# A change to a kernel

A Trainium2 kernel in Tile for eight cores. Each change is traced through the code before it is run; then its result is given, and at the end why.

## The inputs

From the reference program:

~~~python
kernel_name = 'mk_xattn_seq_d1_seqx_r2_40f633'
~~~

The reference program's inputs, by name, type and shape, before any split over the cores:

~~~text
x: bfloat16 [2, 2048, 640]
ctx_2048: bfloat16 [2, 154, 1024]
fside_S_0: bfloat16 [2048]
L0_xattn_W_q: bfloat16 [640, 640]
L0_xattn_W_k: bfloat16 [1024, 640]
L0_xattn_W_v: bfloat16 [1024, 640]
L0_xattn_W_k_ip: bfloat16 [1024, 640]
L0_xattn_W_v_ip: bfloat16 [1024, 640]
L0_xattn_W_out: bfloat16 [640, 640]
L0_xattn_b_out: bfloat16 [640]
~~~

## The kernel

This version passes the check below.

~~~python
from concourse import mybir
import concourse.bass as bass
from concourse.libnrt import PhysicalAddress, get_dma_mask_from_physical, logical_to_physical_core_id
F32 = mybir.dt.float32
BF = mybir.dt.bfloat16
AF = mybir.ActivationFunctionType
ALU = mybir.AluOpType
AX = mybir.AxisListType
ET = mybir.EngineType
EPS2 = 1e-24
LNS = 2.0 ** 20
SCALE = 32 ** -0.5
GROUPS = [list(range(8))]
QUARTER = ("core_b", "hbm")
def input_shard_spec():
    return {
        "x": ("core_a", QUARTER, None),
        "ctx_2048": ("core_a", None, None),
        "fside_S_0": (QUARTER,),
        "L0_xattn_W_k": (None, QUARTER),
        "L0_xattn_W_v": (None, QUARTER),
        "L0_xattn_W_k_ip": (None, QUARTER),
        "L0_xattn_W_v_ip": (None, QUARTER),
    }
def _phys(arm, rank):
    base = arm.logical - arm.logical % 8
    return logical_to_physical_core_id(base + rank, arm.node_id_4, trn_type="TRN2")
def kernel(tc, ins, outs):
    nc = tc.nc
    out = outs[0]
    x = ins["x"].rearrange("b s c -> (b s) c").rearrange("(p k) c -> p k c", k=4)
    ctx = ins["ctx_2048"].rearrange("b t e -> (b t) e")
    out_t = out.rearrange("b s c -> (b s) c").rearrange("(r p k) c -> p r k c", p=128, k=4)
    with (
        tc.sbuf_pool(name="const", bufs=1) as cp,
        tc.sbuf_pool(name="work", bufs=2) as wp,
        tc.sbuf_pool(name="emp", bufs=7) as ep,
        tc.psum_pool(name="psc", bufs=2) as psc,
        tc.psum_pool(name="pgm", bufs=2) as pgm,
        tc.psum_pool(name="pgl", bufs=1) as pgl,
        tc.psum_pool(name="pvz", bufs=1) as pvz,
        tc.psum_pool(name="pmi", bufs=1) as pmi,
        tc.manual_schedule(engines={ET.PE, ET.Activation, ET.DVE, ET.Pool, ET.SP}),
    ):
        def ct(shape, dt, name):
            return cp.tile(shape, dt, name=name)
        V, A, T, P = nc.vector, nc.scalar, nc.tensor, nc.gpsimd
        ctxm = ct([128, 1024], BF, "ctxm")
        ctxl = ct([26, 1024], BF, "ctxl")
        wk, wv, wki, wvi = (ct([128, 8, 160], BF, n) for n in ("wk", "wv", "wki", "wvi"))
        wq = ct([128, 5, 640], BF, "wq")
        wout = ct([128, 5, 640], BF, "wout")
        xs = ct([128, 4, 640], BF, "xs")
        bias = ct([128, 640], BF, "bias")
        mask = ct([128, 4], BF, "mask")
        nc.sync.dma_start(out=ctxm[:], in_=ctx[0:128, :])
        nc.scalar.dma_start(out=ctxl[:], in_=ctx[128:154, :])
        for t, n in ((wk, "L0_xattn_W_k"), (wv, "L0_xattn_W_v"), (wki, "L0_xattn_W_k_ip"), (wvi, "L0_xattn_W_v_ip")):
            nc.sync.dma_start(out=t[:], in_=ins[n].rearrange("(p k) c -> p k c", k=8))
        nc.sync.dma_start(out=xs[:], in_=x)
        nc.sync.dma_start(out=wq[:], in_=ins["L0_xattn_W_q"].rearrange("(p k) c -> p k c", k=5))
        nc.sync.dma_start(out=mask[:], in_=ins["fside_S_0"].rearrange("(p k) -> p k", k=4))
        wo = ins["L0_xattn_W_out"].rearrange("(j g d) c -> j d g c", j=4, g=5)
        for j in range(4):
            nc.sync.dma_start(out=wout[32 * j:32 * j + 32], in_=wo[j])
        nc.sync.dma_start(out=bias[:], in_=ins["L0_xattn_b_out"][:].partition_broadcast(128))
        warm = ct([128, 512], BF, "warm")
        V.memset(warm[:], 0.0)
        ident = ct([128, 128], BF, "ident")
        P.memset(ident[:], 0.0)
        P.affine_select(out=ident[:], in_=ident[:], compare_op=ALU.not_equal, fill=1.0,
                        base=0, pattern=[[-1, 128]], channel_multiplier=1)
        ones = ct([128, 1], BF, "ones")
        kz = ct([128, 5, 4, 128], BF, "kz")
        kbd = ct([128, 5, 128], BF, "kbd")
        kip = ct([128, 5, 16], BF, "kip")
        vipt = ct([128, 480], BF, "vipt")
        gbd = ct([128, 128], BF, "gbd")
        bdv = ct([128, 5, 148], BF, "bdv")
        g2ml = ct([128, 32], BF, "g2ml")
        bdone = ct([128, 4], BF, "bdone")
        vmm = ct([128, 4, 5, 37], BF, "vmm")
        V.memset(ones[:], 1.0)
        for t in (kbd, kip, vipt, gbd, g2ml, bdone):
            V.memset(t[:], 0.0)
        for j in range(4):
            V.memset(bdone[32 * j:32 * j + 32, j:j + 1], 1.0)
        P.memset(bdv[:], 0.0)
        P.memset(vmm[:, :, :, 36:37], 1.0)
        for j in range(4):
            P.memset(bdv[32 * j:32 * j + 22, :, 37 * j + 36:37 * j + 37], 1.0)
        P.memset(kz[:], 0.0)
        A.preload_act_table_set("natural_log_exp_and_others")
        pw = psc.tile([128, 512], F32, name="sc")
        for _ in range(8):
            T.matmul(pw[:], lhsT=warm[:, 0:128], rhs=warm[:], start=True, stop=True)
        ctxT = ct([128, 8, 154], BF, "ctxT")
        for hf in range(2):
            pt = pgm.tile([128, 4, 154], BF, name="gm")
            for k4 in range(4):
                k = hf * 4 + k4
                T.transpose(pt[:, k4, 0:128], ctxm[:, k::8], ident[:])
                T.transpose(pt[:, k4, 128:154], ctxl[:, k::8], ident[0:26, 0:26])
            if hf == 0:
                V.tensor_copy(ctxT[:, 0:4, :], pt[:])
            else:
                A.copy(ctxT[:, 4:8, :], pt[:])
        junk = ct([26, 1024], BF, "junk")
        ssq = ct([26, 1], F32, "ssq")
        A.activation(junk[:], ctxl[:], AF.Square, accum_out=ssq[:])
        V.tensor_scalar(ssq[:], ssq[:], EPS2, None, ALU.max)
        rip = ct([26, 1], F32, "rip")
        A.activation(rip[:], ssq[:], AF.Ln, scale=LNS)
        A.activation(rip[:], rip[:], AF.Exp, scale=-0.5)
        rsel = ct([26, 4], BF, "rsel")
        V.tensor_scalar(rsel[:], ident[0:26, 22:26], rip[:], LNS ** 0.5, ALU.mult, ALU.mult)
        sel = ct([26, 4, 32], BF, "sel")
        V.memset(sel[:], 0.0)
        V.tensor_copy(sel[0:22, :, 0:22], ident[0:22, 0:22].unsqueeze(1).to_broadcast([22, 4, 22]))
        kts = ct([32, 5, 158], BF, "kts")
        vms = ct([128, 160], BF, "vms")
        vls = ct([22, 160], BF, "vls")
        pk = pvz.tile([128, 158], F32, name="vza")
        pk5 = pvz.tile([32, 158], F32, name="vzb")
        for dst, c0, c1 in ((pk, 0, 128), (pk5, 128, 160)):
            for k in range(8):
                T.matmul(dst[:, 0:150], lhsT=wk[:, k, c0:c1], rhs=ctxT[:, k, 0:150], start=k == 0, stop=k == 7)
        pv = psc.tile([128, 160], F32, name="sc")
        pvl = psc.tile([22, 160], F32, name="sc")
        for k in range(8):
            T.matmul(pv[:], lhsT=ctxT[:, k, 0:128], rhs=wv[:, k, :], start=k == 0, stop=k == 7)
        A.copy(vms[:], pv[:])
        for k in range(8):
            T.matmul(pvl[:], lhsT=ctxT[:, k, 128:150], rhs=wv[:, k, :], start=k == 0, stop=k == 7)
        V.tensor_copy(vls[:], pvl[:])
        pg = pgm.tile([128, 150], F32, name="gm")
        for k in range(8):
            T.matmul(pg[:], lhsT=ctxT[:, k, 0:128], rhs=ctxT[:, k, 0:150], start=k == 0, stop=k == 7)
        gmm = ct([128, 128], BF, "gmm")
        A.copy(gmm[:], pg[:, 0:128])
        A.mul(g2ml[:, 0:22], pg[:, 128:150], 2.0)
        for w, lo in ((wki, 150), (wvi, 154)):
            for dst, c0, c1 in ((pk, 0, 128), (pk5, 128, 160)):
                for k in range(8):
                    T.matmul(dst[:, lo:lo + 4], lhsT=w[:, k, c0:c1], rhs=ctxT[:, k, 150:154], start=k == 0, stop=k == 7)
        for g in range(4):
            (V.tensor_copy if g % 2 else A.copy)(kts[:, g, :], pk[32 * g:32 * g + 32, :])
        V.tensor_copy(kts[:, 4, :], pk5[:])
        kT = ct([128, 5, 158], BF, "kT")
        vm4 = ct([128, 4, 160], BF, "vm4")
        vl4 = ct([128, 160], BF, "vl4")
        recv = [ct([128, 8, 640], BF, f"recv{i}") for i in range(4)]
        mine = [ct([128, 640], BF, f"mine{i}") for i in range(4)]
        with tc.collective(replica_groups=GROUPS, shared_outs=[kT[:], vm4[:], vl4[:], *[r[:] for r in recv]], sems=5) as cc:
            for arm in tc.SwitchCoreId([ET.Pool]):
                r = arm.logical % 8
                b, q = r // 4, r % 4
                me = _phys(arm, r)
                taken = 0
                transfers = []
                for q2 in range(4):
                    to = _phys(arm, b * 4 + q2)
                    pa = PhysicalAddress.from_phys(to, node_id=arm.node_id_4)
                    free = get_dma_mask_from_physical(me, to) & ~taken
                    es = [e for e in range(16) if free >> e & 1][:4]
                    assert len(es) == 4
                    m = sum(1 << e for e in es)
                    taken |= m
                    def D(ap):
                        return bass.Dst(ap, rid=pa.rid, pnc=pa.pnc, write_sem=cc.sems[4].sem)
                    transfers.append(bass.RemoteDMATransfer(
                        dma_engine_mask=m,
                        pieces=[([kts[:]], [D(kT[32 * q:32 * q + 32])]),
                                ([vms[:]], [D(vm4[:, q, :])]),
                                ([vls[:]], [D(vl4[32 * q:32 * q + 22, :])])],
                    ))
                cc.remote_dma_fused(transfers)
            cc.wait_inc(cc.sems[4], 16, acquire=[kT[:], vm4[:], vl4[:]])
            pgx = pgm.tile([26, 154], F32, name="gm")
            for k in range(8):
                T.matmul(pgx[:], lhsT=ctxT[:, k, 128:154], rhs=ctxT[:, k, 0:154], start=k == 0, stop=k == 7)
            gx = ct([26, 154], BF, "gx")
            V.tensor_copy(gx[:], pgx[:])
            xT = ct([128, 5, 512], BF, "xT")
            def xtr(k):
                pt = psc.tile([128, 512], BF, name="sc")
                for st in range(4):
                    T.transpose(pt[:, st * 128:(st + 1) * 128], xs[:, st, k::5], ident[:])
                (V.tensor_copy if k % 2 == 0 else A.copy)(xT[:, k, :], pt[:])
            xtr(0)
            xtr(1)
            pmm = pmi.tile([128, 4], F32, name="mi")
            T.matmul(pmm[:], lhsT=gx[:, 0:128], rhs=rsel[:], start=True, stop=True)
            V.tensor_copy(vmm[:].rearrange("p a b c -> p (a b) c")[:, :, 32:36], pmm[:].unsqueeze(1).to_broadcast([128, 20, 4]))
            xtr(2)
            pl = pmi.tile([22, 4], F32, name="mi")
            T.matmul(pl[:], lhsT=gx[:, 128:150], rhs=rsel[:], start=True, stop=True)
            gls = ct([26, 26], BF, "gls")
            V.memset(gls[:], 0.0)
            V.tensor_copy(gls[0:22, 0:22], gx[0:22, 128:150])
            V.tensor_copy(gls[0:22, 22:26], pl[:])
            xtr(3)
            xtr(4)
            pr = pmi.tile([128, 26], F32, name="mi")
            T.matmul(pr[:], lhsT=sel[:].rearrange("p a b -> p (a b)"), rhs=gls[:], start=True, stop=True)
            for j in range(4):
                R = slice(32 * j, 32 * j + 32)
                V.tensor_copy(gbd[R, 32 * j:32 * j + 22], pr[R, 0:22])
                V.tensor_copy(bdv[R, :, 37 * j + 32:37 * j + 36], pr[R, 22:26].unsqueeze(1).to_broadcast([32, 5, 4]))
            wqp = ct([128, 5, 5, 128], BF, "wqp")
            for k in range(5):
                (P if k in (1, 3) else V).tensor_copy(
                    wqp[:, k].rearrange("p g (j d) -> p g j d", d=32),
                    wq[:, k, :].rearrange("p (j g d) -> p g j d", j=4, g=5))
            qT = ct([128, 5, 512], BF, "qT")
            def qproj(g):
                pq = pgm.tile([128, 512], F32, name="gm")
                for k in (0, 2, 4, 1, 3):
                    T.matmul(pq[:], lhsT=wqp[:, k, g, :], rhs=xT[:, k, :], start=k == 0, stop=k == 3)
                A.copy(qT[:, g, :], pq[:])
            qproj(0)
            maskf = ct([128, 4], F32, "maskf")
            V.tensor_copy(maskf[:], mask[:])
            P.tensor_copy(vmm[:].rearrange("p a b c -> p (a b) c")[:, :, 0:32],
                          vm4[:].rearrange("p q c -> p (q c)").rearrange("p (h d) -> p h d", d=32))
            for j in range(4):
                R = slice(32 * j, 32 * j + 32)
                RL = slice(32 * j, 32 * j + 22)
                V.tensor_copy(kbd[R, :, 32 * j:32 * j + 22], kT[R, :, 128:150])
                V.tensor_copy(kz[R, :, j, :], kT[R, :, 0:128])
                P.tensor_copy(bdv[RL, :, 37 * j:37 * j + 32], vl4[RL, :].rearrange("p (g d) -> p g d", d=32))
            for j in range(4):
                R = slice(32 * j, 32 * j + 32)
                V.tensor_copy(kip[R, :, 4 * j:4 * j + 4], kT[R, :, 150:154])
                V.tensor_copy(vipt[R].rearrange("p (g c) -> p g c", c=96)[:, :, 4 * j:4 * j + 4], kT[R, :, 154:158])
            for g in range(1, 5):
                qproj(g)
            xb = ct([128, 4, 640], F32, "xb")
            for st in range(4):
                P.tensor_tensor(xb[:, st, :], xs[:, st, :], bias[:], ALU.add)
            us = ct([80, 640], BF, "us")
            def build_us(hf):
                C = slice(320 * hf, 320 * hf + 320)
                pu = pmi.tile([80, 320], F32, name="mi")
                for g in range(5):
                    T.matmul(pu[:], lhsT=vipt[:, 80 * g:80 * g + 80], rhs=wout[:, g, C], start=g == 0, stop=g == 4)
                V.tensor_copy(us[:, C], pu[:])
            st_ = [dict() for _ in range(4)]
            rows = lambda i: slice(128 * i, 128 * i + 128)
            flat = lambda t: t.rearrange("p a b -> p (a b)")
            def sc_left(i):
                S = st_[i]
                S["eL"] = eL = wp.tile([128, 5, 128], BF, name="eL")
                sc = psc.tile([128, 512], F32, name="sc")
                for g in range(4):
                    T.matmul(sc[:, 128 * g:128 * g + 128], lhsT=kbd[:, g, :], rhs=qT[:, g, rows(i)], start=True, stop=True)
                A.activation(flat(eL[:, 0:4, :]), sc[:], AF.Exp, scale=SCALE)
                sc = psc.tile([128, 512], F32, name="sc")
                T.matmul(sc[:, 0:128], lhsT=kbd[:, 4, :], rhs=qT[:, 4, rows(i)], start=True, stop=True)
                A.activation(eL[:, 4, :], sc[:, 0:128], AF.Exp, scale=SCALE)
            def sc_main(i, g):
                sc = psc.tile([128, 512], F32, name="sc")
                for j in range(4):
                    T.matmul(sc[:, 128 * j:128 * j + 128], lhsT=kz[:, g, j, :], rhs=qT[:, g, rows(i)], start=True, stop=True)
                st_[i]["em", g] = em = ep.tile([128, 4, 128], BF, name="em")
                A.activation(flat(em[:]), sc[:], AF.Exp, scale=SCALE)
            def vz_of(i, g):
                S = st_[i]
                return (S["vza"], g) if g < 3 else (S["vzb"], g - 3)
            def g_main(i, g):
                S = st_[i]
                if g == 0:
                    S["vza"] = pvz.tile([128, 492], F32, name="vza")
                if g == 3:
                    S["vzb"] = pvz.tile([128, 476], F32, name="vzb")
                em = S["em", g]
                gm = pgm.tile([128, 512], F32, name="gm")
                T.matmul(gm[:], lhsT=gmm[:], rhs=flat(em[:]), start=True, stop=True)
                S["pd", g] = pd = ep.tile([128, 4, 128], BF, name="pd")
                V.tensor_tensor(flat(pd[:]), gm[:], flat(em[:]), ALU.mult)
                vz, gg = vz_of(i, g)
                ao = 444 if g < 3 else 296
                v = vz[:, 148 * gg:148 * gg + 148]
                T.matmul(v, lhsT=S["eL"][:, g, :], rhs=bdv[:, g, :], start=gg == 0, stop=False, skip_group_check=True)
                for j in range(4):
                    T.matmul(v[:, 37 * j:37 * j + 37], lhsT=em[:, j, :], rhs=vmm[:, j, g, :], start=False, stop=True, skip_group_check=True)
                T.matmul(vz[:, ao + 16 * gg:ao + 16 * gg + 16], lhsT=qT[:, g, rows(i)], rhs=kip[:, g, :], start=False, stop=True, skip_group_check=True)
            def g_left(i, g):
                S = st_[i]
                if g == 0:
                    S["gl"] = pgl.tile([128, 4, 128], F32, name="gl")
                tgt = S["gl"][:, g, :] if g < 4 else S["vzb"][:, 348:476]
                for j in range(4):
                    T.matmul(tgt[32 * j:32 * j + 32, :], lhsT=g2ml[:], rhs=S["em", g][:, j, :], start=g == 0, stop=False, skip_group_check=True)
            def g_finish(i):
                S = st_[i]
                eL = S["eL"]
                T.matmul(S["vzb"][:, 348:476], lhsT=gbd[:], rhs=eL[:, 4, :], start=False, stop=True, skip_group_check=True)
                T.matmul(flat(S["gl"][:]), lhsT=gbd[:], rhs=flat(eL[:, 0:4, :]), start=False, stop=True, skip_group_check=True)
                S["pL"] = pL = wp.tile([128, 5, 128], BF, name="pL")
                V.tensor_tensor(pL[:, 4, :], S["vzb"][:, 348:476], eL[:, 4, :], ALU.mult)
                V.tensor_tensor(pL[:, 0:4, :], S["gl"][:], eL[:, 0:4, :], ALU.mult)
            def s_main(i, g):
                s4 = st_[i]["vzb"][:, 328 + 4 * g:332 + 4 * g]
                pd = st_[i]["pd", g]
                for j in range(4):
                    T.matmul(s4[:, j:j + 1], lhsT=pd[:, j, :], rhs=ones[:], start=False, stop=False, skip_group_check=True)
            def s_left(i):
                for g in range(5):
                    s4 = st_[i]["vzb"][:, 328 + 4 * g:332 + 4 * g]
                    T.matmul(s4, lhsT=st_[i]["pL"][:, g, :], rhs=bdone[:], start=False, stop=True, skip_group_check=True)
            def norm(i, part):
                S = st_[i]
                if part == 0:
                    S["zr"] = wp.tile([128, 20], F32, name="zr")
                    S["sn"] = wp.tile([128, 20, 4], F32, name="sn")
                    S["at"] = wp.tile([128, 20, 32], BF, name="at")
                    S["asb"] = wp.tile([128, 12, 4], F32, name="asb")
                vz, h0, nh = ((S["vza"], 0, 12), (S["vzb"], 12, 8))[part]
                H = slice(h0, h0 + nh)
                t = vz[:, 0:37 * nh].rearrange("p (h c) -> p h c", c=37)
                zr = S["zr"]
                V.reciprocal(zr[:, H], t[:, :, 36])
                V.tensor_tensor(S["sn"][:, H, :], t[:, :, 32:36], zr[:, H].unsqueeze(2).to_broadcast([128, nh, 4]), ALU.mult)
                if part == 0:
                    A.copy(S["asb"][:], vz[:, 444:492].rearrange("p (h n) -> p h n", n=4))
                V.tensor_tensor(S["at"][:, H, :], t[:, :, 0:32], zr[:, H].unsqueeze(2).to_broadcast([128, nh, 32]), ALU.mult)
            def tail1(i):
                S = st_[i]
                n2 = wp.tile([128, 20], F32, name="n2")
                zr = S["zr"]
                V.tensor_tensor(n2[:], S["vzb"][:, 328:348], zr[:], ALU.mult)
                V.tensor_tensor(n2[:], n2[:], zr[:], ALU.mult)
                V.tensor_scalar(n2[:], n2[:], EPS2, None, ALU.max)
                S["rn"] = rn = wp.tile([128, 20], F32, name="rn")
                A.activation(n2[:], n2[:], AF.Ln, scale=LNS)
                A.activation(rn[:], n2[:], AF.Exp, scale=-0.5)
            def tail2(i):
                S = st_[i]
                S["f"] = f = wp.tile([128, 20, 4], F32, name="f")
                K = 2.0 * SCALE * LNS ** -0.5
                V.tensor_tensor(f[:], S["sn"][:], S["rn"][:].unsqueeze(2).to_broadcast([128, 20, 4]), ALU.mult)
                V.scalar_tensor_tensor(f[:, 12:20, :], S["vzb"][:, 296:328].rearrange("p (h n) -> p h n", n=4), K, f[:, 12:20, :], ALU.mult, ALU.add)
                V.scalar_tensor_tensor(f[:, 0:12, :], S["asb"][:], K, f[:, 0:12, :], ALU.mult, ALU.add)
                mx = wp.tile([128, 20], F32, name="mx")
                V.tensor_reduce(mx[:], f[:], axis=AX.X, op=ALU.max)
                V.tensor_tensor(f[:], f[:], mx[:].unsqueeze(2).to_broadcast([128, 20, 4]), ALU.subtract)
                S["pe"] = pe = wp.tile([128, 20, 4], F32, name="pe")
                A.activation(pe[:], f[:], AF.Exp, scale=0.5 * LNS ** 0.5)
            def tail3(i):
                S = st_[i]
                sm = wp.tile([128, 20], F32, name="sm")
                V.tensor_reduce(sm[:], S["pe"][:], axis=AX.X, op=ALU.add)
                V.reciprocal(sm[:], sm[:])
                S["pip"] = pip = wp.tile([128, 20, 4], BF, name="pip")
                V.scalar_tensor_tensor(pip[:], S["pe"][:], maskf[:, i:i + 1], sm[:].unsqueeze(2).to_broadcast([128, 20, 4]), ALU.mult, ALU.mult)
            def tr(i):
                S = st_[i]
                pt = pmi.tile([128, 6, 128], BF, name="mi")
                atf = flat(S["at"][:])
                for g in range(5):
                    T.transpose(pt[:, g, :], atf[:, 128 * g:128 * g + 128], ident[:])
                T.transpose(pt[0:80, 5, :], flat(S["pip"][:]), ident[:])
                S["aT"] = aT = wp.tile([128, 5, 128], BF, name="aT")
                S["pT"] = pT = wp.tile([80, 128], BF, name="pT")
                A.copy(aT[:], pt[:, 0:5, :])
                A.copy(pT[:], pt[0:80, 5, :])
            def outproj(i, hf):
                S = st_[i]
                C = slice(320 * hf, 320 * hf + 320)
                po = pmi.tile([128, 320], F32, name="mi")
                for g in range(5):
                    T.matmul(po[:], lhsT=S["aT"][:, g, :], rhs=wout[:, g, C], start=g == 0, stop=False)
                T.matmul(po[:], lhsT=S["pT"][:], rhs=us[:, C], start=False, stop=True)
                if i == 3:
                    V.tensor_tensor(mine[i][:, C], po[:], xb[:, i, C], ALU.add)
                else:
                    tmp = wp.tile([128, 320], F32, name="tmp")
                    A.copy(tmp[:], po[:])
                    P.tensor_tensor(mine[i][:, C], tmp[:], xb[:, i, C], ALU.add)
            def send(i):
                for arm in tc.SwitchCoreId([ET.Pool, ET.SP]):
                    r = arm.logical % 8
                    root = _phys(arm, 0)
                    masks = [get_dma_mask_from_physical(_phys(arm, q), root) for q in range(8)]
                    if r == 0:
                        nc.sync.dma_start(out=out_t[:, 0, i, :], in_=mine[i][:])
                        cc.wait_inc(cc.sems[i], sum(bin(m).count("1") for m in masks[1:]), acquire=[recv[i][:]])
                        nc.sync.dma_start(out=out_t[:, 1:8, i, :], in_=recv[i][:, 1:8, :])
                    else:
                        pa = PhysicalAddress.from_phys(root, node_id=arm.node_id_4)
                        cc.remote_dma(recv[i][:, r, :], mine[i][:], remote_sem=cc.sems[i], pid=pa.pnc,
                                      routing_id=pa.rid, dma_engine_mask=masks[r])
            sc_left(0)
            sc_main(0, 0)
            for i in range(4):
                p = i - 1
                for g in range(5):
                    if g < 4:
                        sc_main(i, g + 1)
                    elif i < 3:
                        sc_left(i + 1)
                        sc_main(i + 1, 0)
                    g_main(i, g)
                    if g == 0 and i:
                        s_main(p, 4)
                        s_left(p)
                        norm(p, 1)
                        tail1(p)
                    g_left(i, g)
                    if g >= 1 and g - 1 != 3:
                        pass
                    if i:
                        if g == 1:
                            tail2(p)
                        elif g == 2:
                            tail3(p)
                            tr(p)
                        elif g == 3:
                            outproj(p, 0)
                        elif g == 4:
                            outproj(p, 1)
                    elif g in (1, 2):
                        build_us(g - 1)
                    if g == 3:
                        s_main(i, 0)
                        s_main(i, 1)
                        s_main(i, 2)
                        norm(i, 0)
                g_finish(i)
                s_main(i, 3)
                if i == 3:
                    s_main(3, 4)
                    s_left(3)
                    norm(3, 1)
                    tail1(3)
                    tail2(3)
                    tail3(3)
                    tr(3)
                    outproj(3, 0)
                    outproj(3, 1)
                if i:
                    send(p)
            send(3)
~~~

## The check

Each version is built for the chip and then run in the instruction-level simulator with its race detector on. The run must end, and the outputs must be finite and agree with the reference within bounds. A version can fail by a data race, a semaphore race, a deadlock, NaN or inf, wrong values, a read of memory that it has not written, or a refusal by the build. The simulator fills memory that was never written with NaN and refuses most reads of bytes that still belong to an earlier tile. Tile gives a tile its slot at its first write; tiles of one tag take their slots in the order in which the code first writes them, while other ready work may be reordered; a deadlock over slots is found when the kernel is built. The race detector takes semaphore waits and drains, with what follows from them, as order. Queue order serves between TensorE's matmuls and transposes, except in the row-tile case below; on another engine it does not order a compute instruction's write after an earlier compute instruction's read, whatever the distance. It also counts as data races, when nothing orders them, two engines on one PSUM bank and 32-partition quadrant, reads included; two matmuls from different row tiles of one tiling mode into one bank and quadrant; and two Pool instructions in which different Q7 cores both read or both write the same 16 partitions, the cores being counted from each operand's start partition. A wait on an engine's compute instruction covers its earlier compute instructions. Most reads of SBUF or PSUM bytes last written under another tensor's name are refused, padding included.

## Change 1, to the kernel above

~~~diff
--- before.py
+++ after.py
@@ -10,6 +10,8 @@
 EPS2 = 1e-24
 LNS = 2.0 ** 20
 SCALE = 32 ** -0.5
+ZMAX = 1e15
+ZSPAN = 1e9
 GROUPS = [list(range(8))]
 QUARTER = ("core_b", "hbm")
 def input_shard_spec():
@@ -35,6 +37,7 @@
         tc.sbuf_pool(name="const", bufs=1) as cp,
         tc.sbuf_pool(name="work", bufs=2) as wp,
         tc.sbuf_pool(name="emp", bufs=7) as ep,
+        tc.sbuf_pool(name="exact", bufs=1) as fp,
         tc.psum_pool(name="psc", bufs=2) as psc,
         tc.psum_pool(name="pgm", bufs=2) as pgm,
         tc.psum_pool(name="pgl", bufs=1) as pgl,
@@ -272,11 +275,11 @@
                 if g == 0:
                     S["vza"] = pvz.tile([128, 492], F32, name="vza")
                 if g == 3:
-                    S["vzb"] = pvz.tile([128, 476], F32, name="vzb")
+                    S["vzb"] = pgm.tile([128, 476], F32, name="gm") if "vname" in S else pvz.tile([128, 476], F32, name="vzb")
                 em = S["em", g]
                 gm = pgm.tile([128, 512], F32, name="gm")
                 T.matmul(gm[:], lhsT=gmm[:], rhs=flat(em[:]), start=True, stop=True)
-                S["pd", g] = pd = ep.tile([128, 4, 128], BF, name="pd")
+                S["pd", g] = pd = fp.tile([128, 4, 128], BF, name=f"pd{g}") if "vname" in S else ep.tile([128, 4, 128], BF, name="pd")
                 V.tensor_tensor(flat(pd[:]), gm[:], flat(em[:]), ALU.mult)
                 vz, gg = vz_of(i, g)
                 ao = 444 if g < 3 else 296
@@ -312,6 +315,7 @@
             def norm(i, part):
                 S = st_[i]
                 if part == 0:
+                    S["w"] = wp.tile([128, 20], F32, name="w")
                     S["zr"] = wp.tile([128, 20], F32, name="zr")
                     S["sn"] = wp.tile([128, 20, 4], F32, name="sn")
                     S["at"] = wp.tile([128, 20, 32], BF, name="at")
@@ -321,10 +325,71 @@
                 t = vz[:, 0:37 * nh].rearrange("p (h c) -> p h c", c=37)
                 zr = S["zr"]
                 V.reciprocal(zr[:, H], t[:, :, 36])
+                V.scalar_tensor_tensor(S["w"][:, H], zr[:, H], ZSPAN, t[:, :, 36], ALU.mult, ALU.add)
                 V.tensor_tensor(S["sn"][:, H, :], t[:, :, 32:36], zr[:, H].unsqueeze(2).to_broadcast([128, nh, 4]), ALU.mult)
                 if part == 0:
                     A.copy(S["asb"][:], vz[:, 444:492].rearrange("p (h n) -> p h n", n=4))
                 V.tensor_tensor(S["at"][:, H, :], t[:, :, 0:32], zr[:, H].unsqueeze(2).to_broadcast([128, nh, 32]), ALU.mult)
+            def check(i):
+                S = st_[i]
+                w = S["w"]
+                V.tensor_scalar(w[:], w[:], ZMAX, None, ALU.is_le)
+                okc = wp.tile([128, 1], F32, name="okc")
+                V.tensor_reduce(okc[:], w[:], axis=AX.X, op=ALU.add)
+                S["okb"] = okb = wp.tile([128, 1], BF, name="okb")
+                V.tensor_copy(okb[:], okc[:])
+            def check2(i):
+                S = st_[i]
+                pc = pmi.tile([1, 1], F32, name="mi")
+                T.matmul(pc[:], lhsT=S["okb"][:], rhs=ones[:], start=True, stop=True)
+                S["cnt"] = cnt = cp.tile([1, 1], mybir.dt.int32, name=f"cnt{i}")
+                V.tensor_copy(cnt[:], pc[:])
+            def exact(i):
+                cnt = nc.values_load(st_[i]["cnt"][:], engines=(ET.PE, ET.Activation, ET.DVE, ET.Pool), min_val=0, max_val=2560)
+                with tc.If(cnt < 2560, preferred_fallthrough_block=False):
+                    S = st_[i] = {"vname": "gm"}
+                    S["eL"] = eL = fp.tile([128, 5, 128], BF, name="eL")
+                    for g in range(5):
+                        sm_ = psc.tile([128, 512], F32, name="sc")
+                        sl_ = psc.tile([128, 128], F32, name="sc")
+                        T.matmul(sm_[:], lhsT=qT[:, g, rows(i)], rhs=kz[:, g].rearrange("p a b -> p (a b)"), start=True, stop=True)
+                        T.matmul(sl_[:], lhsT=qT[:, g, rows(i)], rhs=kbd[:, g, :], start=True, stop=True)
+                        sm4 = sm_[:].rearrange("p (j t) -> p j t", j=4)
+                        sl4 = sl_[:].rearrange("p (j t) -> p j t", j=4)[:, :, 0:22]
+                        mx = fp.tile([128, 4, 2], F32, name="fmx")
+                        V.tensor_reduce(mx[:, :, 0], sm4, axis=AX.X, op=ALU.max)
+                        V.tensor_reduce(mx[:, :, 1], sl4, axis=AX.X, op=ALU.max)
+                        V.tensor_tensor(mx[:, :, 0], mx[:, :, 0], mx[:, :, 1], ALU.max)
+                        d = fp.tile([128, 4, 150], F32, name="fd")
+                        V.tensor_tensor(d[:, :, 0:128], sm4, mx[:, :, 0:1].to_broadcast([128, 4, 128]), ALU.subtract)
+                        V.tensor_tensor(d[:, :, 128:150], sl4, mx[:, :, 0:1].to_broadcast([128, 4, 22]), ALU.subtract)
+                        es = fp.tile([128, 4, 128], BF, name="fes")
+                        el = fp.tile([128, 4, 32], BF, name="fel")
+                        V.memset(el[:], 0.0)
+                        A.activation(es[:], d[:, :, 0:128], AF.Exp, scale=SCALE)
+                        A.activation(el[:, :, 0:22], d[:, :, 128:150], AF.Exp, scale=SCALE)
+                        pt = pmi.tile([128, 5, 128], BF, name="mi")
+                        for j in range(4):
+                            T.transpose(pt[:, j, :], es[:, j, :], ident[:])
+                        T.transpose(pt[:, 4, :], el[:].rearrange("p a b -> p (a b)"), ident[:])
+                        S["em", g] = em = fp.tile([128, 4, 128], BF, name=f"em{g}")
+                        V.tensor_copy(em[:], pt[:, 0:4, :])
+                        V.tensor_copy(eL[:, g, :], pt[:, 4, :])
+                    for g in range(5):
+                        g_main(i, g)
+                        g_left(i, g)
+                    g_finish(i)
+                    for g in range(5):
+                        s_main(i, g)
+                    s_left(i)
+                    norm(i, 0)
+                    norm(i, 1)
+                    tail1(i)
+                    tail2(i)
+                    tail3(i)
+                    tr(i)
+                    outproj(i, 0)
+                    outproj(i, 1)
             def tail1(i):
                 S = st_[i]
                 n2 = wp.tile([128, 20], F32, name="n2")
@@ -379,6 +444,7 @@
                     A.copy(tmp[:], po[:])
                     P.tensor_tensor(mine[i][:, C], tmp[:], xb[:, i, C], ALU.add)
             def send(i):
+                exact(i)
                 for arm in tc.SwitchCoreId([ET.Pool, ET.SP]):
                     r = arm.logical % 8
                     root = _phys(arm, 0)
@@ -412,11 +478,13 @@
                         pass
                     if i:
                         if g == 1:
+                            check(p)
                             tail2(p)
                         elif g == 2:
                             tail3(p)
                             tr(p)
                         elif g == 3:
+                            check2(p)
                             outproj(p, 0)
                         elif g == 4:
                             outproj(p, 1)
@@ -434,7 +502,9 @@
                     s_left(3)
                     norm(3, 1)
                     tail1(3)
+                    check(3)
                     tail2(3)
+                    check2(3)
                     tail3(3)
                     tr(3)
                     outproj(3, 0)
~~~

### Trace

1. The hunks, in order.
- Constants `ZMAX` = 1e15 and `ZSPAN` = 1e9.
- SBUF pool `exact`, one buffer per tag.
- `g_main`: with "vname" in `S`, `vzb` comes from `pgm` tag "gm" and `pd` from `fp`.
- `norm`: new work tile `w`, [128,20] F32, written in both parts.
- `check`, `check2`: `okc`, `okb`, a [1,1] PSUM tile in "mi", and int32 `cnt{i}`.
- `exact`: a register load on four engines, then an `If` that recomputes block i into `mine[i]`.
- `send` calls `exact` first.
- The loop and the tail at i = 3 call the checks.

2. Space. Tags of `fp`: eL 1280, five em 5120, five pd 5120, fd 2400, fes 1024, fel 256, fmx 32; about 15 KiB per partition. Const is near 130 KB (recv 40960, xb 10240 and four weights 10240 the largest), work near 17 KB, emp 14 KB. The total is near 176 KB, well under the 208 KiB that the Trainium skill's SBUF page gives as usable. PSUM: 2+2+1+2+1 = 8 banks as before. No new tag appears, and 476 F32 = 1904 bytes fits a "gm" bank.

3. `w`: who writes it before `check` reads all 20 columns? Part 0 writes columns 0:12 at g = 3 of trip i. Part 1 writes 12:20 at g = 0 of trip i+1, and `check(p)` comes at g = 1. For i = 3, `norm(3, 1)` precedes `check(3)`. The operands of `V.scalar_tensor_tensor(S["w"][:, H], zr[:, H], ZSPAN, t[:, :, 36], ...)` are one SBUF and one PSUM tensor, so at most one tensor input is in PSUM. Closed. Slots: w(p) is last read at g = 1, before w(i) is made at g = 3; two buffers suffice.

4. The count. `is_le` gives 0 or 1; 20 ones sum to 20, exact in BF16. `ones` has 128 rows, so the matmul gives at most 128 × 20 = 2560, exact in F32 and int32, and equal to `max_val`. The reduce writes F32, so no low-precision accumulation occurs. Every sum Z between about 1e-6 and 1e15 passes. With 150 exponentials of modest scores Z is on the order of hundreds; the inputs' scale is not printed, so either branch must be sound.

5. Does `pc` in "mi" (one buffer) make a cycle? Trip i, g = 2: `tr(p)` writes `pt`, ACT copies it to aT and pT. Trip i, g = 3: the `pc` matmul waits for those copies, DVE reads `pc`, then `outproj(p, 0)` takes the slot. Each release is issued earlier than the next taker. At the tail, `check2(3)` follows `tail2(3)`; the earlier "mi" tile is `po` of `outproj(2, 1)`, already copied by ACT. `tr(3)` follows the read of `pc`. No cycle.

6. State on entering `exact(p)` at the end of trip i, p = i − 1. `vza` of i: last read in `norm(i, 0)` at g = 3; its one slot is free for the fallback. `vzb` of i: still live, since `s_main(i, 4)` and `norm(i, 1)` run in the next trip. Taking "vzb" again would block, but `S = st_[i] = {"vname": "gm"}` sends it to "gm". `gl` of i: last read in `g_finish(i)`, already issued. "sc": `sc_main(i+1, 0)` and `sc_left(i+1)` have their Exp reads issued. So no slot needed by the branch is held by later work.

7. "gm" inside the branch, two slots. g = 0, 1, 2: one `gm` each, freed by the `pd` multiply. g = 3: the `gm` matmul writes first, then the first `v` matmul writes `vzb`; both slots are in use. g = 4: `gm` needs the slot of g = 3, whose reader `V.tensor_tensor(flat(pd[:]), gm[:], ...)` is earlier and needs only `em`. It is freed. `vzb` is released after `tail2`, inside the same branch. `g_main(i+1, 0)` comes later. Closed.

8. Accumulation bits with `vzb` in a reused bank. For g = 3, gg = 0, so the first `v` has `start=True` over 128 partitions. The PSUM page of the Trainium skill says such a matmul clears the whole 2 KiB bank on the quadrants written. The first later writes to 296.., 328.. and 348:476 use `start=False` onto clear bits. All `s_main` calls in the branch follow g = 4, after the clear. `gl` gets `start=g == 0` on each quadrant. As a question: does any `s_main` touch `vzb` before it exists? No; in the branch it is called after `g_finish(i)`.

9. Work tiles in the branch. zr, sn, at, asb, w of i and pL of i are live; those of p are finished (`tail1(p)`, `outproj(p, 1)` and `s_left(p)` are issued). Two buffers hold i's and the fallback's. Then trip i+1 makes zr(i+1) at g = 3, when the fallback's are done. For `exact(2)` and then `exact(3)`, both follow the tail of 3; nothing remains live except finished tiles.

10. Arithmetic of the branch. `T.matmul(sm_[:], lhsT=qT[:, g, rows(i)], rhs=kz[:, g]...)`: K = 128, M = 128, N = 512 F32, one bank. `sl_` needs the second "sc" slot; both are read by DVE before the next g. `kbd` column 32j+t holds token 128+t, so the slice 0:22 matches. Each head's row maximum is taken over 128 + 22 scores and subtracted; Exp takes inputs ≤ 0. `pt` is [128,5,128] BF, 1280 bytes, unit-step even runs, as the transpose rule wants. `el` is wholly zeroed before its 22 columns are written, so no unwritten pad is transposed; zero pads meet zero rows of `bdv`. The subtraction scales numerators and Z alike; `sn`, `at` and the norm are divided by zr, so the result is the same function. The raw IP scores come from `qT` and `kip`, unaffected.

11. `mine[i]`: does the DMA in `send` take it before the branch rewrites it? `exact(i)` is first in `send`, and Tile orders the DMA behind both writers. For i < 3 the path is ACT to `tmp`, then Pool from SBUF, so Pool never touches PSUM. All Pool operands on this path start at partition 0.

12. The branch's engines: PE, ACT, DVE and Pool are those in `values_load`; no DMA lies inside, so SP needs no register. `cnt{i}` is written by DVE under its own name before the load. Activation functions in the branch are Square-free: Exp, Ln, copy, all of the preloaded set. How `values_load` and `preferred_fallthrough_block` work inside is not printed, and the verdict does not rest on it.

13. Stale Python state: does later code read an old `st_[p]`? After `send(p)` nothing uses index p. `cnt` is fetched before `st_[i]` is replaced.

14. Weighing. No fault was met. The riskiest new access is the fallback's `vzb` while block i's own is live; the line `S["vzb"] = pgm.tile([128, 476], F32, name="gm") if "vname" in S` closes it, with the two-slot count of step 7. The remaining risk is the conditional's build under the manual schedule. The forecast is a pass.

Verdict before the run: it passes the check (chance of passing: 77 in 100).

### Result

The version passed the check.

## Why change 1 passed

A near version deadlocked:

~~~text
concourse.bass_interp.DeadlockException: Deadlock detected!
Tile vza_1161 (needed by I-1166, InstMatmult from kernel.py::287) is waiting for a slot of tag 'vza' (without tag= or offset=, a tile's tag is its name) of pool 'pvz' (bufs=1); all of that tag's slots are held by vza_1000.
If the tiles on a line above must be live at the same time, raise bufs= for their tag or give some of them another tag.
Core 0, ins I-1167, InstMatmult from kernel.py::289 deadlocked waiting for instruction I-1166, InstMatmult from kernel.py::287 to start in instruction I-1167
[cut]
~~~

From that version to this one:

~~~diff
--- before.py
+++ after.py
@@ -316,4 +316,5 @@
                 S = st_[i]
                 if part == 0:
+                    S["w"] = wp.tile([128, 20], F32, name="w")
                     S["zr"] = wp.tile([128, 20], F32, name="zr")
                     S["sn"] = wp.tile([128, 20, 4], F32, name="sn")
@@ -325,4 +326,5 @@
                 zr = S["zr"]
                 V.reciprocal(zr[:, H], t[:, :, 36])
+                V.scalar_tensor_tensor(S["w"][:, H], zr[:, H], ZSPAN, t[:, :, 36], ALU.mult, ALU.add)
                 V.tensor_tensor(S["sn"][:, H, :], t[:, :, 32:36], zr[:, H].unsqueeze(2).to_broadcast([128, nh, 4]), ALU.mult)
                 if part == 0:
@@ -331,8 +333,5 @@
             def check(i):
                 S = st_[i]
-                w = wp.tile([128, 20], F32, name="w")
-                for vz, h0, nh in ((S["vza"], 0, 12), (S["vzb"], 12, 8)):
-                    t = vz[:, 0:37 * nh].rearrange("p (h c) -> p h c", c=37)
-                    V.scalar_tensor_tensor(w[:, h0:h0 + nh], S["zr"][:, h0:h0 + nh], ZSPAN, t[:, :, 36], ALU.mult, ALU.add)
+                w = S["w"]
                 V.tensor_scalar(w[:], w[:], ZMAX, None, ALU.is_le)
                 okc = wp.tile([128, 1], F32, name="okc")
~~~

The easiest place to break was the slot of `vza`, one buffer in `pvz`. In trip i, `g_main(i, 0)` makes `vza` of block i at its first `v` matmul, before the `g == 1` branch calls `check(p)`. A read of block p's `vza` inside `check(p)` would therefore come after a write that must wait for that very tile's release.

This version reads the denominators earlier: `V.scalar_tensor_tensor(S["w"][:, H], zr[:, H], ZSPAN, t[:, :, 36], ALU.mult, ALU.add)` stands in `norm`. Part 0 runs at g = 3 of the block's own trip, so the last read of `vza` is issued before the next block's `vza` is written. `check` then takes `w = S["w"]` from SBUF.

The near version had `for vz, h0, nh in ((S["vza"], 0, 12), (S["vzb"], 12, 8)):` in `check`. Its message says that `vza_1161` waits for a slot held by `vza_1000`, and that I-1167 waits for I-1166 to start. In the code's order `s_left(p)` follows that matmul on TensorE, `tail1(p)` on VectorE needs the sums of `s_left(p)`, and the late read in `check(p)` follows `tail1(p)`, so the release never comes.

Rule, from the message and the code: with one slot per tag and each engine's order fixed by the manual schedule, no reader of the old tile may stand, or depend on work that stands, behind the first write of the next on its engine.

On a chip. No chip run of this version is shown, and a pass in the simulator leaves that open.

The trace in hindsight. The forecast was right. Step 3 placed the deciding write, part 0 at g = 3 and `check(p)` at g = 1, but closed only whether `w` is written, the memories of its operands and its own two slots. Step 6 gave the slot fact, "`vza` of i: last read in `norm(i, 0)` at g = 3", without the normal path's danger.

Step 14's "The riskiest new access is the fallback's `vzb`" is a judgement that passed over the read of the denominators against the single `vza` slot, where the near run deadlocked.

Step 10 is wrong in "divided by zr": `zr` holds the reciprocal of Z and the code multiplies by it. The conclusion of that step stands.

The pass settles the doubt about building the conditional. Whether the fallback executed is not shown.

To carry over. When a check on an accumulator is added to a software-pipelined Tile loop, place its read of a one-buffer PSUM tile before the code that first writes the next tile of that tag, and keep the result in SBUF for later use.
